# A change to a kernel

A Trainium2 kernel in Tile. Each change is traced through the code before it is run; then its result is given, and at the end why.

## The reference

~~~python
import numpy as np
import jax
import jax.numpy as jnp
def _softmax(x, axis=-1):
    return jax.nn.softmax(x, axis=axis)
def _gelu(x):
    return jax.nn.gelu(x, approximate=True)
def _silu(x):
    return jax.nn.silu(x)
def _sigmoid(x):
    return jax.nn.sigmoid(x)
def _layernorm(x, axis=-1, eps=1e-5):
    m = jnp.mean(x, axis=axis, keepdims=True)
    v = jnp.var(x, axis=axis, keepdims=True)
    return (x - m) / jnp.sqrt(v + eps)
def _scatter_add(tgt, idx, src, axis=0):
    return tgt.at[idx].add(src)
def _segment_sum(src, seg, n):
    return jax.ops.segment_sum(src, seg, n)
kernel_name = 'mk_gnn_preln_d1_gnn_64_194223'
def setup_inputs(seed: int = 0):
    np.random.seed(seed)
    _w = jnp.asarray
    def _rec_inputs():
        import jax
        import jax.numpy as jnp
        _gk = jax.random.key(seed)
        x = -0.000202 + 1 * jax.random.normal(jax.random.fold_in(_gk, 1), (100000, 64), jnp.float32)
        _s = jax.random.randint(jax.random.fold_in(_gk, 2), (1600000,), 0, 100000, jnp.int32)
        _d = jax.random.randint(jax.random.fold_in(_gk, 3), (1600000,), 0, 100000, jnp.int32)
        _loop = jnp.arange(100000, dtype=jnp.int32)
        src = jnp.concatenate([_s, _d, _loop])
        dst = jnp.concatenate([_d, _s, _loop])
        _o = jnp.argsort(dst, stable=True)
        src = src[_o]
        dst = dst[_o]
        return x, src, dst
    x, src, dst = _rec_inputs()
    def _L0_gnn_setup():
        import jax, jax.numpy as jnp
        import numpy as np
        V = 100000
        E = 1600000
        C_IN = 64
        C_OUT = 64
        key = jax.random.key(seed)
        k1, k2, k3, k4, k5 = jax.random.split(key, 5)
        features = jax.random.normal(k1, (V, C_IN), dtype=jnp.float32)
        src = jax.random.randint(k2, (E,), 0, V, dtype=jnp.int32)
        tgt = jnp.sort(jax.random.randint(k3, (E,), 0, V, dtype=jnp.int32))
        W = jax.random.normal(k4, (C_OUT, 2 * C_IN), dtype=jnp.float32) * (1.0 / np.sqrt(2 * C_IN))
        b = jax.random.normal(k5, (C_OUT,), dtype=jnp.float32) * 0.01
        return {'features': features, 'src': src, 'tgt': tgt, 'W': W, 'b': b}
    _L0_gnn_all = _L0_gnn_setup()
    _L0_gnn_in = {k: v for k, v in _L0_gnn_all.items() if k in ('W', 'b', )}
    del _L0_gnn_all
    return {
        "x": x,
        "src": src,
        "dst": dst,
        "L0_gnn_W": _L0_gnn_in["W"],
        "L0_gnn_b": _L0_gnn_in["b"],
    }
def reference(x, src, dst, L0_gnn_W, L0_gnn_b):
    import jax
    import jax.numpy as jnp
    def _L0_gnn_ref(features, src, tgt, W, b):
        import jax, jax.numpy as jnp
        import numpy as np
        V = 100000
        E = 1600000
        C_IN = 64
        C_OUT = 64
        num_v = features.shape[0]
        local = features[tgt]
        nbr = features[src]
        x = jnp.concatenate([local, nbr - local], axis=-1)
        y = jnp.einsum('ec,oc->eo', x, W) + b
        s = jax.ops.segment_sum(y, tgt, num_segments=num_v)
        cnt = jax.ops.segment_sum(jnp.ones((y.shape[0],), y.dtype), tgt, num_segments=num_v)
        cnt = cnt[:, None]
        return jnp.where(cnt > 0, s / jnp.maximum(cnt, 1.0), 0.0)
    h = jnp.maximum(_layernorm(x, axis=-1), 0.0)
    x = x + _L0_gnn_ref(h, src, dst, L0_gnn_W, L0_gnn_b)
    return x
~~~

## The kernel

This version passes the check below. Parts that the changes do not touch are left out, as marked.

~~~python
from contextlib import ExitStack, nullcontext
import numpy as np
import concourse.bacc as bacc
import concourse.bass as bass
import concourse.tile as tile
from concourse import mybir
from concourse._compat import with_exitstack
from concourse.bass import ds
from concourse.bass_utils import run_bass_kernel_spmd
from concourse.masks import make_identity
F32 = mybir.dt.float32
BF16 = mybir.dt.bfloat16
I32 = mybir.dt.int32
I16 = mybir.dt.int16
AF = mybir.ActivationFunctionType
ALU = mybir.AluOpType
AX = mybir.AxisListType
PSUM = bass.MemoryType.PSUM
DRAM = bass.MemoryType.DRAM
POOL = mybir.EngineType.Pool
SP = mybir.EngineType.SP
DVE = mybir.EngineType.DVE
ACT = mybir.EngineType.Activation
P = 128
EPS = 1e-5
J = 28
CHUNK = P * J
SB = 19
KB = 103
U0 = 3
KG = 16
JH = 14
LAG = 3
GATHER = 1250
STEP = 1300
GAP = 8
JA = 16
CH = 512
NT = CH // P
CS = 640
NB = CS // P
KH = P // 2
KS = P // 2
HALF = 256
NH = CH // HALF
SPILL = 128
PAD = 128
D = 4
NX = NT
BIAS = 0x30000000
END = 0x3A000000
H = 384
PIECE = 1536
COUNTS = 2
GAIN = 2.0 ** 40
PART = 1024
TG = 3
SUB = 8
def f32_of(bits):
    return float(np.array([bits], np.uint32).view(np.float32)[0])
def rows_of(v):
    return -(-(v + 2 * P) // (P * SUB)) * P * SUB
def nodes_per_step(npt):
    return max(t for t in range(4, 29, 4) if npt % t == 0)
def plan(v, e):
    wl = 1 << int(np.log2(82 * v / CH * 1.05))
    ew = wl - PAD
    turns = max(1, min((P // 2 - U0) // SB,
                       round((e - FIRST * CHUNK - 2 * U0 * ew) / (2 * SB * ew + KB * CHUNK))))
    nw = 2 * (U0 + turns * SB)
    chunks = -(-(e - nw * ew) // CHUNK)
    return wl, nw, max(chunks, turns * KB)
FIRST = 68
@with_exitstack
def gnn_preln(ctx: ExitStack, tc, x, src_w, dst_w, src_p, dst_p, src_a, dst_a, wT, b, out, V, E):
    nc = tc.nc
    R, C = x.shape
    C1 = C + 1
    C3 = 3 * C
    CE = C3 + 1
    CT = C3 + 2
    NPT = R // P
    T = nodes_per_step(NPT)
    NW, EW = src_w.shape
    WL = EW + PAD
    SETS = NW // 2
    NCB = -(-V // CS)
    NHB = 2 * NCB
    CSH = CS // 2
    NS = NCB + NX
    NE = NS + 1
    SL = 6
    AHEAD = 8
    NTB = -(-NCB // TG)
    RT = max(R, NCB * CS)
    NCH = src_p.shape[0]
    PA = NCH - (SETS - U0) // SB * KB
    NMT = -(-NCH // P)
    NF = src_a.shape[0]
    ASIDE = V + P
    assert NT == 4 and NB == 5 and CSH == 2 * P + KH
    assert 2 * C == P and NS % 2 == 1 and NW <= P and PA >= 0
    consts = ctx.enter_context(tc.tile_pool(name="consts", bufs=1))
    dram = ctx.enter_context(tc.tile_pool(name="dram", bufs=1, space=DRAM))
    hb = dram.tile([R, C], F32, name="hb")
    h3 = dram.tile([RT, CT], BF16, name="h3")
    acc = dram.tile([R, C1], F32, name="acc")
    base_f = dram.tile([NMT, P], F32, name="base_f")
    base_i = dram.tile([NMT, P], I32, name="base_i")
    wb_d = dram.tile([NW, 1], I32, name="wb_d")
    ksort = dram.tile([NW * WL + NX * P, 1], I32, name="ksort")
    sr_d = dram.tile([SETS, NS, 2, P], I16, name="sr_d")
    dt_d = dram.tile([-(-NS // SL), P, SETS, SL * 2 * NH * D], I16, name="dt_d")
    xs_d = dram.tile([SPILL, NW], I32, name="xs_d")
    xt_d = dram.tile([SPILL, NW, NH * D], I16, name="xt_d")
    tables = dram.tile([NTB, P, TG, NB * CT], BF16, name="tables")
    ident = consts.tile([P, P], F32, name="ident")
    make_identity(nc, ident)
    iota = consts.tile([P, P], F32, name="iota")
    nc.gpsimd.iota(iota, pattern=[[1, P]], base=0, channel_multiplier=0,
                   allow_small_or_imprecise_dtypes=True)
    eps = consts.tile([P, 1], F32, name="eps")
    nc.vector.memset(eps, EPS)
    w_mean = consts.tile([P, 2, C], F32, name="w_mean")
    w_own = consts.tile([P, 2, C], F32, name="w_own")
# ... lines 126 to 131 left out
    base_b = consts.tile([P, NMT * P], F32, name="base_b")
    base_r = consts.tile([1, NMT * P], I32, name="base_r")
    pcol = consts.tile([P, 1], F32, name="pcol")
    nc.gpsimd.iota(pcol, pattern=[[0, 1]], base=0, channel_multiplier=1,
                   allow_small_or_imprecise_dtypes=True)
    wb_r = consts.tile([1, NW], I32, name="wb_r")
    turns = consts.tile([1, 2], I32, name="turns")
    ones = consts.tile([P, 1], F32, name="ones")
    nc.vector.memset(ones, 1.0)
    odd = consts.tile([P, 8], F32, name="odd")
    nc.vector.memset(odd, 0.0)
    x_v = x.rearrange("(p t) c -> p t c", p=P)
    hb_v = hb.rearrange("(p t) c -> p t c", p=P)
    h3_v = h3[:R].rearrange("(p t) c -> p t c", p=P)
    acc_v = acc.rearrange("(p t) c -> p t c", p=P)
    out_v = out.rearrange("(p t) c -> p t c", p=P)
    cps = ctx.enter_context(tc.tile_pool(name="cps", bufs=1, space=PSUM))
    c32 = cps.tile([P, (NT * P + HALF) // 2], I32, name="c32")
    with tc.tile_pool(name="c16s", bufs=1) as c16s:
        c16_s = c16s.tile([P, NT * P + HALF], I16, name="c16_s")
        nc.gpsimd.iota(c16_s[:, :NT * P].rearrange("p (b s) -> p b s", b=NT), pattern=[[P, NT], [0, P]], base=0,
                       channel_multiplier=1)
        nc.gpsimd.iota(c16_s[:, NT * P:], pattern=[[1, HALF]], base=0, channel_multiplier=0)
        nc.vector.tensor_scalar(c32, c16_s.bitcast(I32), 0, None, op0=ALU.bitwise_or)
    c16 = c32.bitcast(I16)
    who = c16[:, :NT * P].rearrange("p (b s) -> p b s", b=NT)
    upto = c16[:, NT * P:]
    with tc.tile_pool(name="pre", bufs=2) as pre, tc.tile_pool(name="small", bufs=4) as small, \
            tc.tile_pool(name="pre_ps", bufs=1, space=PSUM) as pre_ps, \
            tc.tile_pool(name="st_ps", bufs=2, space=PSUM) as st_ps:
        xts = {}
        def load_x(t):
            if t < NPT:
                xts[t] = pre.tile([P, T, C], F32, name="xt", bufs=4)
                nc.sync.dma_start(xts[t], x_v[:, t:t + T])
        load_x(0)
        load_x(T)
        zeros = pre.tile([P, T, C1], F32, name="zeros", bufs=1)
        nc.gpsimd.memset(zeros, 0.0)
        for r in range(R, RT, P):
            n = min(P, RT - r)
            nc.scalar.dma_start(h3[r:r + n], zeros.rearrange("p t c -> p (t c)").bitcast(BF16)[:n, :CT])
        b_sb = pre.tile([P, C], F32, name="b_sb", bufs=1)
        nc.sync.dma_start(b_sb, b.to_broadcast([P, C]))
        b3 = pre.tile([3 * 32, 2, C], BF16, name="b3", bufs=1)
        nc.vector.memset(b3, 0.0)
        b_part = pre.tile([P, C], BF16, name="b_part", bufs=1)
# ... lines 179 to 182 left out
        ones3 = pre.tile([3 * 32, P], BF16, name="ones3", bufs=1)
        nc.vector.memset(ones3, 1.0)
        least = small.tile([P, NMT], F32, name="least", bufs=1)
        most = small.tile([P, NMT], F32, name="most", bufs=1)
        nc.vector.memset(least, 0.0)
        nc.vector.memset(most, 0.0)
        def bounds(m):
            n = min(P, NCH - m * P)
            d = pre.tile([P, CHUNK], I32, name="d")
            nc.sync.dma_start(d[:n], dst_p[m * P:m * P + n].rearrange("c p j -> c (p j)"))
            nc.vector.tensor_reduce(least[:n, m:m + 1], d[:n], axis=AX.X, op=ALU.min)
            if m == NMT - 1:
                nc.vector.scalar_tensor_tensor(d[:n], d[:n], float(V), d[:n], op0=ALU.is_lt, op1=ALU.mult)
            nc.vector.tensor_reduce(most[:n, m:m + 1], d[:n], axis=AX.X, op=ALU.max)
            if m < NMT - 1:
                return
            span = small.tile([P, NMT], F32, name="span", bufs=1)
            nc.vector.tensor_sub(span, most, least)
            nc.vector.tensor_reduce(odd[:, 0:1], span, axis=AX.X, op=ALU.max)
            nc.vector.tensor_scalar(odd[:, 0:1], odd[:, 0:1], float(P), None, op0=ALU.is_ge)
            l_ps = pre_ps.tile([NMT, P], F32, name="l_ps")
            nc.tensor.transpose(l_ps, least, ident)
            l_f = small.tile([NMT, P], F32, name="l_f", bufs=1)
            nc.vector.tensor_copy(l_f, l_ps)
            l_i = small.tile([NMT, P], I32, name="l_i", bufs=1)
# ... lines 208 to 212 left out
        for t in range(0, NPT, T):
# ... lines 214 to 216 left out
            st = st_ps.tile([P, 5, T], F32, name="st")
            nc.vector.tensor_reduce(st[:, 0], xt, axis=AX.X, op=ALU.add)
            nc.vector.tensor_scalar_mul(st[:, 1], st[:, 0], 1.0 / C)
            nc.vector.tensor_sub(xt, xt, st[:, 1, :, None].to_broadcast([P, T, C]))
            sq = pre.tile([P, T, C], F32, name="sq", bufs=3)
# ... lines 222 to 226 left out
            parts = pre.tile([P, T, CT], BF16, name="parts", bufs=3)
# ... lines 228 to 233 left out
            own = pre.tile([P, T, C], F32, name="own")
            for u in range(0, T, SUB):
                n = min(SUB, T - u)
                t_ps = st_ps.tile([P, SUB // 2, P], F32, name="t_ps")
                for i in range(n // 2):
                    nc.tensor.transpose(t_ps[:, i], xt[:, u + 2 * i:u + 2 * i + 2].rearrange("p a c -> p (a c)"), ident)
                hT = pre.tile([P, SUB // 2, P], F32, name="hT")
                nc.scalar.copy(hT[:, :n // 2], t_ps[:, :n // 2])
                o_ps = st_ps.tile([P, SUB, C], F32, name="o_ps")
# ... lines 243 to 253 left out
    with tc.tile_pool(name="rows", bufs=5) as rows, \
            tc.tile_pool(name="index", bufs=2) as index, \
            tc.tile_pool(name="rows_ps", bufs=1, space=PSUM) as rows_ps:
        last = {}
        def number(at, engine, most):
            with tc.issue_after(last[engine].ins):
                return nc.values_load(at, engines=[engine], min_val=0, max_val=most)
        def behind():
            return tc.issue_after(last[DVE].ins) if DVE in last else nullcontext()
        later = []
        count = [0, 0]
        def add_later(due, add):
            later.append((count[0] + due, add))
        def add_now(all_of_them=False):
            while later and (all_of_them or (later[0][0] <= count[0] and count[0] - count[1] >= GAP)):
                later.pop(0)[1]()
                count[1] = count[0]
        def one_hot(out, numbers, n):
            shape = [out.shape[0], out.shape[1], n // D, D]
            nc.vector.tensor_tensor(out.rearrange("p k (a d) -> p k a d", d=D),
                                    numbers[:, :, None].to_broadcast(shape),
                                    upto[:shape[0], :n].rearrange("p (a d) -> p a d", d=D)[:, None].to_broadcast(shape),
                                    ALU.is_equal)
        def chunks(first, n, dynamic=None):
            def load(q):
                k = min(KG, n - q)
                at = slice(first + q, first + q + k) if dynamic is None else ds(dynamic + q, k)
                si = index.tile([P, KG, J], I32, name="si")
                nc.sync.dma_start(si[:, :k], src_p[at].rearrange("k p j -> p k j"))
                di = index.tile([P, KG, J], I32, name="di")
                nc.sync.dma_start(di[:, :k], dst_p[at].rearrange("k p j -> p k j"))
                rel = index.tile([P, KG, J], F32, name="rel", bufs=1)
                nc.vector.tensor_sub(rel[:, :k], di[:, :k], base_b[:, at][:, :, None].to_broadcast([P, k, J]))
                near = index.tile([P, KG, J, D], I16, name="near")
                nc.vector.tensor_scalar(near[:, :k], rel[:, :k, :, None].to_broadcast([P, k, J, D]), float(2 * CH), None,
                                        op0=ALU.min)
                to = index.tile([P, KG], I32, name="to", bufs=3)
                nc.vector.tensor_scalar(to[:, :k], base_b[:, at], pcol, None, op0=ALU.add)
                return si, near, to
            def addition(q, rows_to, sums):
                if dynamic is None:
                    nc.gpsimd.indirect_dma_start(
                        out=acc, out_offset=bass.IndirectOffsetOnAxis(ap=rows_to, axis=0),
                        in_=sums, in_offset=None, compute_op=ALU.add)
                else:
                    at = number(base_r[0:1, ds(dynamic + q, 1)], POOL, V)
                    nc.gpsimd.dma_start(acc[ds(at, P)], sums, accum_op=ALU.add)
            ahead = load(0)
            before = None
            for q in range(n + 1):
                u = q % KG
                if q < n and u == 0:
                    si, near, to = ahead
                if q < n:
                    hot = rows.tile([P, J, P], BF16, name="hot", bufs=3)
                    nb = rows.tile([P, J, CT], BF16, name="nb")
                if before is not None:
                    ps = rows_ps.tile([P, CE], F32, name="ps")
                for j in range(J):
                    if q < n and j % JH == 0:
                        with behind():
                            one_hot(hot[:, j:j + JH], near[:, u, j:j + JH], P)
                    if q < n:
                        last[POOL] = nc.gpsimd.indirect_dma_start(
                            out=nb[:, j], out_offset=None, in_=h3,
                            in_offset=bass.IndirectOffsetOnAxis(ap=si[:, u, j:j + 1], axis=0))
                        count[0] += 1
                    if before is not None:
                        nc.tensor.matmul(ps, lhsT=before[1][:, j], rhs=before[2][:, j, :CE], start=j == 0, stop=j == J - 1)
                    if q < n:
                        add_now()
                        yield
                if u == KG - 2 and q + 2 < n:
                    with behind():
                        ahead = load(q + 2)
                if before is not None:
                    sums = rows.tile([P, C1], F32, name="sums", bufs=LAG + 2)
                    with behind():
                        nc.vector.tensor_reduce(sums[:, :C], ps[:, :C3].rearrange("p (s c) -> p c s", s=3),
                                                axis=AX.X, op=ALU.add)
                        nc.vector.tensor_copy(sums[:, C:], ps[:, C3:])
                    add_later((LAG - 1) * J, lambda b=before[0], s=sums: addition(*b, s))
                if q < n:
                    before = ((q, to[:, u:u + 1]), hot, nb)
            add_now(True)
        def drain(events):
            for _ in events:
                pass
        def sort_windows(keys, piece, small, ps):
            whole = keys.bitcast(I32)
            nc.sync.dma_start(whole[:, :EW], dst_w)
            wb = piece.tile([NW, 4], F32, name="wb", bufs=1)
            nc.vector.tensor_reduce(wb[:, 0:1], whole[:, :EW], axis=AX.X, op=ALU.min)
            nc.vector.tensor_scalar_min(wb[:, 0:1], wb[:, 0:1], float(V - CH))
            last[DVE] = nc.vector.tensor_reduce(wb[:, 1:2], whole[:, :EW], axis=AX.X, op=ALU.max)
            yield 2 * EW
            nc.vector.tensor_sub(wb[:, 2:3], wb[:, 1:2], wb[:, 0:1])
            nc.vector.tensor_scalar(odd[:NW, 1:2], wb[:, 2:3], float(CH), None, op0=ALU.is_ge)
            wb_i = piece.tile([NW, 1], I32, name="wb_i", bufs=1)
# ... lines 353 to 355 left out
            for a in range(0, EW, PART):
                n = min(PART, EW - a)
                d = whole[:, a:a + n]
                s = piece.tile([NW, PART], I32, name="s")
                nc.sync.dma_start(s[:, :n], src_w[:, a:a + n])
                own = piece.tile([NW, PART], I32, name="own", bufs=1)
                nc.vector.tensor_tensor(own[:, :n], s[:, :n], d, ALU.is_equal)
                nc.vector.tensor_scalar(d, d, wb[:, 0:1], None, op0=ALU.subtract)
                q = piece.tile([NW, PART], I32, name="q", bufs=1)
                nc.vector.tensor_scalar_add(q[:, :n], d, float(NCB * CS))
                nc.vector.copy_predicated(s[:, :n], own[:, :n], q[:, :n])
                nc.vector.tensor_scalar(s[:, :n], s[:, :n], 10, BIAS | 1, op0=ALU.logical_shift_left, op1=ALU.bitwise_or)
                last[DVE] = nc.vector.scalar_tensor_tensor(d, d, 1, s[:, :n],
                                               op0=ALU.logical_shift_left, op1=ALU.bitwise_or)
                yield 6 * n
            nc.vector.memset(keys[:, EW:], f32_of(END))
            def exchange(lo, hi, tmp):
                last[ACT] = nc.scalar.copy(tmp, lo)
                nc.vector.tensor_tensor(lo, tmp, hi, ALU.min)
                last[DVE] = nc.vector.tensor_tensor(hi, tmp, hi, ALU.max)
            def merge(p, k):
                def blocks(b, q, m):
                    r = keys[:, 2 * p * b:2 * p * (b + q)].rearrange("p (b l) -> p b l", l=2 * p)
                    if k < p:
                        r = r[:, :, k:2 * p - k]
                    r = r.rearrange("p b (m s t) -> p b m s t", s=2, t=k)
                    tmp = ps.tile([NW, PIECE], F32, name="tmp")
                    exchange(r[:, :, :, 0], r[:, :, :, 1],
                             tmp[:, :q * m * k].rearrange("p (b m t) -> p b m t", b=q, t=k))
                def run(a, n):
                    tmp = ps.tile([NW, PIECE], F32, name="tmp")
                    exchange(keys[:, a:a + n], keys[:, a + k:a + k + n], tmp[:, :n])
                def groups(a, n):
                    r = keys[:, a:a + 2 * k * n].rearrange("p (m s t) -> p m s t", s=2, t=k)
                    tmp = ps.tile([NW, PIECE], F32, name="tmp")
                    exchange(r[:, :, 0], r[:, :, 1], tmp[:, :n * k].rearrange("p (m t) -> p m t", t=k))
                nb = WL // (2 * p)
                m = 1 if k == p else p // k - 1
                off = 0 if k == p else k
                parts = []
                if m * k <= PIECE:
# ... lines 397 to 415 left out
            L = 2 * H - 1
            pos = piece.tile([NW, NHB + 2], F32, name="pos", bufs=1)
            nc.vector.memset(pos[:, 0:1], 0.0)
            nc.vector.memset(pos[:, NHB + 1:], float(EW))
            junk = piece.tile([NW, 2, L], BF16, name="junk", bufs=1)
            bound_i = piece.tile([NW, NHB + 1], I32, name="bound_i", bufs=1)
            nc.gpsimd.iota(bound_i, pattern=[[CSH, NHB + 1]], base=0, channel_multiplier=0)
            nc.vector.tensor_scalar(bound_i, bound_i, 10, BIAS, op0=ALU.logical_shift_left, op1=ALU.bitwise_or)
            bound = piece.tile([NW, NHB + 1], F32, name="bound", bufs=1)
            nc.vector.tensor_scalar_mul(bound, bound_i.bitcast(F32), GAIN)
            nth = 0
            def around(c):
                a = min(max(c // 2 * step + c % 2 * (step // 2) - H, 0), WL - L)
                return slice(a, a + L)
            def count_next():
                nonlocal nth
                nth += 1
                nc.scalar.activation(junk[:, 0], keys[:, around(nth)], AF.Sign, bias=bound[:, nth:nth + 1],
                                     scale=-GAIN, accum_out=pos[:, nth:nth + 1])
# ... lines 435 to 470 left out
            end = piece.tile([NX, P], F32, name="end", bufs=1)
            nc.vector.memset(end, f32_of(END))
            nc.sync.dma_start(ksort[NW * WL:].rearrange("(x s) o -> x (s o)", x=NX), end.bitcast(I32))
            lo = piece.tile([NW, NHB + 2], F32, name="lo", bufs=1)
# ... lines 475 to 478 left out
            for c in range(here + 1, NHB + 1):
                if nth < here:
                    count_next()
                last[DVE] = nc.vector.tensor_scalar(junk[:, 1], keys[:, around(c)], f32_of(BIAS + (c * CSH << 10)), None, op0=ALU.is_lt,
                                        op1=ALU.add, accum_out=pos[:, c:c + 1])
                yield 1050
            while nth < here:
                count_next()
            nc.vector.tensor_scalar(pos[:, 1:nth + 1], pos[:, 1:nth + 1], 0.5, L / 2, op0=ALU.mult, op1=ALU.add)
            edge = piece.tile([NW, 4, NHB], F32, name="edge", bufs=1)
            mid = pos[:, 1:NHB + 1]
            nc.vector.tensor_scalar(edge[:, 0], mid, float(L), None, op0=ALU.is_ge)
            nc.vector.tensor_scalar(edge[:, 1], mid, 0.0, None, op0=ALU.is_le)
            nc.vector.tensor_scalar(edge[:, 2], lo[:, 1:NHB + 1], 0.0, None, op0=ALU.is_gt)
            nc.vector.tensor_mul(edge[:, 1], edge[:, 1], edge[:, 2])
            nc.vector.tensor_add(mid, mid, lo[:, 1:NHB + 1])
            size = piece.tile([NW, NHB + 1], F32, name="size", bufs=1)
            nc.vector.tensor_sub(size, pos[:, 1:], pos[:, :NHB + 1])
            nc.vector.tensor_scalar(odd[:NW, 2:3], size[:, NHB:], float(NX * P), None, op0=ALU.is_gt)
            nc.vector.tensor_reduce(odd[:NW, 3:5], edge[:, :2], axis=AX.X, op=ALU.max)
            par = small.tile([NW, 2], F32, name="par", bufs=1)
            par_i = piece.tile([NW, 1], I32, name="par_i", bufs=1)
# ... lines 501 to 504 left out
            row = small.tile([NW, 1], F32, name="row", bufs=1)
            nc.gpsimd.iota(row, pattern=[[0, 1]], base=0, channel_multiplier=WL,
                           allow_small_or_imprecise_dtypes=True)
            at = piece.tile([NW, NS, 2], F32, name="at", bufs=1)
            for q in range(2):
                nc.vector.scalar_tensor_tensor(at[:, :NCB, q], size[:, :NHB].rearrange("w (c q) -> w c q", q=2)[:, :, 0],
                                               par[:, q:q + 1], pos[:, :NHB].rearrange("w (c q) -> w c q", q=2)[:, :, q],
                                               op0=ALU.mult, op1=ALU.add)
                for i in range(NX):
                    nc.vector.tensor_scalar(at[:, NCB + i, q:q + 1], pos[:, NHB:NHB + 1], float(i * P + q * KS), None,
                                            op0=ALU.add)
            at_i = small.tile([NW, NS, 2], I32, name="at_i", bufs=1)
            nc.vector.tensor_scalar(at_i, at, row, None, op0=ALU.add)
            first = small.tile([NW, NS, 2], I32, name="first", bufs=1)
            nc.gpsimd.iota(first, pattern=[[CS, NS], [CSH - KH, 2]], base=BIAS >> 10, channel_multiplier=0)
            turned = piece.tile([NW, 2], F32, name="turned", bufs=1)
            nc.vector.tensor_scalar(turned, par, float(CSH - KH), None, op0=ALU.mult)
            for q in range(2):
                nc.vector.tensor_scalar(first[:, :NCB, q], first[:, :NCB, q], turned[:, q:q + 1], None, op0=ALU.add)
            nc.vector.memset(first[:, NCB:], (BIAS >> 10) + NCB * CS)
            limit = small.tile([NW, 2], F32, name="limit", bufs=1)
            nc.vector.tensor_scalar(limit[:, 0:1], par[:, 0:1], float(KH), float(CSH), op0=ALU.mult, op1=ALU.add)
            nc.vector.tensor_scalar(limit[:, 1:2], par[:, 0:1], float(-KH), float(CSH + KH), op0=ALU.mult, op1=ALU.add)
            fit = small.tile([NW, NHB], F32, name="fit", bufs=1)
            nc.vector.tensor_scalar_min(fit, size[:, :NHB], float(KS))
            more = piece.tile([NW, NHB], F32, name="more", bufs=1)
            nc.vector.tensor_sub(more, size[:, :NHB], fit)
            over = small.tile([NW, NHB], F32, name="over", bufs=1)
            nc.vector.tensor_tensor_scan(over, ones[:NW].to_broadcast([NW, NHB]), more, 0.0, op0=ALU.mult, op1=ALU.add)
            nc.vector.tensor_scalar(odd[:NW, 5:6], over[:, NHB - 1:], float(SPILL), None, op0=ALU.is_gt)
            slots[:] = at_i, first, row, fit, over, limit
            last.pop(DVE)
        def find_beyond(piece):
            row, fit, over = slots[2:5]
            beyond = piece.tile([NW, 2, SPILL], F32, name="beyond", bufs=1)
            xpos, xno = beyond[:, 0], beyond[:, 1]
            upto_s = piece.tile([NW, NHB], F32, name="upto_s", bufs=1)
            for s in range(SPILL):
                nc.vector.scalar_tensor_tensor(upto_s, over, float(s), fit, op0=ALU.is_le, op1=ALU.mult,
                                               accum_out=xpos[:, s:s + 1])
                if s % 16 == 15:
                    yield
            nc.vector.tensor_scalar(xno, iota[:NW, :SPILL], over[:, NHB - 1:], None, op0=ALU.is_ge)
            nc.vector.tensor_add(xpos, xpos, iota[:NW, :SPILL])
            nc.vector.tensor_scalar(xpos, xpos, row, float(KS), op0=ALU.add, op1=ALU.add)
            xin = piece.tile([NW, SPILL], F32, name="xin", bufs=1)
            nc.vector.tensor_scalar(xin, xno, -1.0, 1.0, op0=ALU.mult, op1=ALU.add)
            nc.vector.tensor_mul(xpos, xpos, xin)
            b_ps = g_ps.tile([P, 512], F32, name="gp")
            b_ps = b_ps[:, :2 * NW].rearrange("p (i w) -> p i w", i=2)
            for i in range(2):
                nc.tensor.transpose(b_ps[:, i], beyond[:, i], ident[:NW, :NW])
            xat = piece.tile([P, NW], I32, name="xat", bufs=1)
            nc.vector.tensor_copy(xat, b_ps[:, 0])
            xno = piece.tile([P, NW], F32, name="xno", bufs=1)
            nc.vector.tensor_copy(xno, b_ps[:, 1])
            yield
            kx = piece.tile([P, NW], I32, name="kx", bufs=1)
            for w in range(NW):
                last[POOL] = nc.gpsimd.indirect_dma_start(
                    out=kx[:, w:w + 1], out_offset=None, in_=ksort,
                    in_offset=bass.IndirectOffsetOnAxis(ap=xat[:, w:w + 1], axis=0))
                if w % 8 == 7:
                    yield
            xs = piece.tile([P, NW], I32, name="xs", bufs=1)
            nc.vector.tensor_scalar(xs, kx, 10, None, op0=ALU.logical_shift_right)
            nc.vector.tensor_scalar(xs, xs, float(-(BIAS >> 10)), float(V), op0=ALU.add, op1=ALU.min)
            nc.sync.dma_start(xs_d, xs)
            nc.vector.tensor_scalar(kx, kx, 1, CH - 1, op0=ALU.logical_shift_right, op1=ALU.bitwise_and)
            rx = piece.tile([P, NW], F32, name="rx", bufs=1)
            nc.vector.scalar_tensor_tensor(rx, xno, float(2 * CH), kx, op0=ALU.mult, op1=ALU.add)
            xt = piece.tile([P, NW, NH, D], I16, name="xt", bufs=1)
            for half in range(NH):
                nc.vector.tensor_scalar(xt[:, :, half], rx[:, :, None].to_broadcast([P, NW, D]), float(-half * HALF), None,
                                        op0=ALU.add)
            nc.sync.dma_start(xt_d.rearrange("s w i -> s (w i)"), xt.rearrange("s w h d -> s (w h d)"))
        def fill_slots(piece):
            at_i, first, limit = *slots[:2], slots[5]
            rest = find_beyond(piece)
            for c0 in range(0, NS, SL):
                m = min(SL, NS - c0)
                mb = min(max(NCB - c0, 0), m)
                kf = piece.tile([NW, SL, 2, KS], I32, name="kf", bufs=2)
                for c in range(m):
                    for q in range(2):
                        last[POOL] = nc.gpsimd.indirect_dma_start(
                            out=kf[:, c, q], out_offset=None, in_=ksort,
                            in_offset=bass.IndirectOffsetOnAxis(ap=at_i[:, c0 + c, q:q + 1], axis=0))
                kf = kf.rearrange("w c q s -> w (c q) s")[:, :2 * m]
                sr = piece.tile([NW, 2 * SL, KS], I32, name="sr", bufs=1)[:, :2 * m]
                nc.vector.tensor_scalar(sr, kf, 10, None, op0=ALU.logical_shift_right)
                nc.vector.tensor_tensor(sr, sr, first[:, c0:c0 + m].rearrange("w c q -> w (c q)")[:, :, None]
                                        .to_broadcast([NW, 2 * m, KS]), ALU.subtract)
                df = piece.tile([NW, SL, P], F32, name="df", bufs=1)
                past = df.bitcast(I32).rearrange("w c (q s) -> w (c q) s", q=2)[:, :2 * mb]
                if mb:
                    for q in range(2):
                        of = [a.rearrange("w (c q) s -> w c q s", q=2)[:, :, q] for a in (past, sr[:, :2 * mb])]
                        nc.vector.tensor_scalar(*of, limit[:, q:q + 1], float(2 * CS), op0=ALU.is_ge, op1=ALU.mult)
                    nc.vector.tensor_tensor(sr[:, :2 * mb], sr[:, :2 * mb], past, ALU.add)
                s16 = piece.tile([NW, 2 * SL, KS], I16, name="s16", bufs=2)
# ... lines 606 to 615 left out
                dt = piece.tile([P, SETS, SL, 2, NH, D], I16, name="dt", bufs=1)
                n4 = 512 // NW
                for c in range(0, m, n4):
                    n = min(n4, m - c)
                    t_ps = g_ps.tile([P, 512], F32, name="gp")
# ... lines 621 to 638 left out
        def pairs(base, n, late=None):
            total = a_ps.tile([P, NT, 512], F32, name="total")
            tabs, srs, dts, owns, beyond, ghots, dhots, gs = {}, {}, {}, {}, {}, {}, {}, {}
            def fetch(t):
# ... lines 643 to 645 left out
                if s < NS and s % SL == 0:
                    m = min(SL, NS - s)
                    srs[u, s // SL] = sr = load.tile([P, SL, 2, P], I16, name="srs", bufs=4)
# ... lines 649 to 651 left out
                    dts[u, s // SL] = dt = load.tile([P, SL, 2 * NH, D], I16, name="dt", bufs=4)
                    nc.sync.dma_start(dt[:, :m].rearrange("p c i d -> p (c i d)"),
                                      dt_d[s // SL][:, ds(base + u, 1), :m * 2 * NH * D].rearrange("p o i -> p (o i)"))
                if s < NCB and s % TG == 0:
                    m = min(TG, NCB - s)
                    tabs[u, s // TG] = tab = load.tile([P, TG, NB, CT], BF16, name="tab")
                    nc.sync.dma_start(tab[:, :m].rearrange("p c b f -> p (c b f)"),
                                      tables[s // TG][:, :m].rearrange("p c x -> p (c x)"))
                if s == 2 * SL:
                    owns[u] = load.tile([P, 2, NT, CT], BF16, name="own", bufs=1)
                    for i in range(2):
                        at = number(wb_r[0:1, ds((base + u) * 2 + i, 1)], SP, V - CH)
                        nc.sync.dma_start(owns[u][:, i], h3[ds(at, CH)].rearrange("(b p) f -> p b f", p=P))
                if s == (late if late and u == 0 else NE // 4):
                    at = ds((base + u) * 2, 2)
                    xs = load.tile([P, 2], I32, name="xs", bufs=2)
                    nc.sync.dma_start(xs, xs_d[:, at])
                    xt = load.tile([P, 2 * NH, D], I16, name="xt", bufs=2)
                    nc.sync.dma_start(xt.rearrange("p i d -> p (i d)"), xt_d[:, at].rearrange("s w i -> s (w i)"))
                    rows_x = load.tile([P, 2, CT], BF16, name="rows_x", bufs=2)
                    beyond[u] = xs, xt, rows_x
                if s == (NE - 2 if late and u == 0 else NE // 3):
                    xs, xt, rows_x = beyond[u]
                    for i in range(2):
                        last[POOL] = nc.gpsimd.indirect_dma_start(
                            out=rows_x[:, i], out_offset=None, in_=h3,
                            in_offset=bass.IndirectOffsetOnAxis(ap=xs[:, i:i + 1], axis=0))
            def one_hots(t):
                u, s = divmod(t, NE)
                if u < n:
                    m = min(2, NS - s)
                    mb = min(max(NCB - s, 0), m)
                    c = s % SL
                    gh = hots.tile([P, 2, 2, NT, P], BF16, name="gh")
                    for a, z, to in ((0, mb, NT - 1), (mb, m, NT)):
                        if a < z:
                            shape = [P, 2 * (z - a), to, P]
# ... lines 689 to 692 left out
                    dh = hots.tile([P, 2, 2, CH], BF16, name="dh")
                    one_hot(dh[:, :m].rearrange("p c i (h n) -> p (c i h) n", h=NH),
                            dts[u, s // SL][:, c:c + m].rearrange("p c i d -> p (c i) d"), HALF)
                    if m < 2:
                        one_hot(dh[:, 1].rearrange("p i (h n) -> p (i h) n", h=NH), beyond[u][1], HALF)
                    for i in range(2):
                        ghots[t + i], dhots[t + i] = gh[:, i], dh[:, i]
            def pick(t):
                u, s = divmod(t, NE)
                if u < n and s < NS:
                    gp = g_ps.tile([P, 512], F32, name="gp")
                    gp = gp[:, :2 * CE].rearrange("p (i c) -> p i c", i=2)
                    gs[t] = hots.tile([P, 2, CE], BF16, name="gs")
                    block = s < NCB
                    for i in range(2):
                        if not block:
                            parts = [(b, owns[u][:, i, b]) for b in range(NT)]
                        else:
                            row = tabs[u, s // TG][:, s % TG]
                            parts = [(b, row[:, b + 2 * i]) for b in range(NT - 1)]
                        for b, of in parts:
                            nc.tensor.matmul(gp[:, i], lhsT=ghots[t][:, i, b], rhs=of[:, :CE],
                                             start=b == 0, stop=b == len(parts) - 1)
                    if block:
                        nc.scalar.copy(gs[t][:KS], gp[:KS])
                        nc.scalar.copy(gs[t][KS:], gp[KS:, ::-1])
                    else:
                        nc.scalar.copy(gs[t], gp)
            def put(t):
                u, s = divmod(t, NE)
                for i in range(2):
                    for b in range(NT):
                        o = 2 * i + b // 2
                        nc.tensor.matmul(total[:, o, b % 2 * CE:b % 2 * CE + CE],
                                         lhsT=dhots[t][:, i, b * P:b * P + P],
                                         rhs=gs[t][:, i] if s < NS else beyond[u][2][:, i, :CE],
                                         start=s == 0 and b % 2 == 0, stop=s == NE - 1, skip_group_check=True)
                if s < NE - 1:
                    return
                whole = load.tile([P, NT, 2 * CE], F32, name="whole", bufs=1)
                for o in range(NT):
                    nc.scalar.copy(whole[:, o], total[:, o, :2 * CE])
                whole = whole.rearrange("p o (k c) -> p (o k) c", k=2)
                for i in range(2):
                    sums = load.tile([P, NT, C1], F32, name="wsums", bufs=4)
                    for b in range(NT):
                        nc.vector.tensor_reduce(sums[:, b, :C], whole[:, NT * i + b, :C3].rearrange("p (s c) -> p c s", s=3),
                                                axis=AX.X, op=ALU.add)
                    nc.vector.tensor_copy(sums[:, :, C:], whole[:, NT * i:NT * i + NT, C3:])
                    def addition(w=(base + u) * 2 + i, sums=sums):
                        at = number(wb_r[0:1, ds(w, 1)], POOL, V - CH)
                        nc.gpsimd.dma_start(acc[ds(at, CH)].rearrange("(b p) c -> p b c", p=P), sums, accum_op=ALU.add)
                    add_later((LAG - 1) * J, addition)
            for t in range(AHEAD):
                fetch(t)
            one_hots(0)
            pick(0)
            for t in range(0, n * NE, 2):
                fetch(t + AHEAD)
                fetch(t + AHEAD + 1)
# ... lines 753 to 759 left out
        with tc.tile_pool(name="few", bufs=1) as few:
            ev = chunks(0, PA)
            owed = 0.0
            def gathers(ns):
                nonlocal owed
                owed += ns
                while owed > 0:
                    next(ev, None)
                    owed -= GATHER
            with tc.tile_pool(name="keys", bufs=1) as big, tc.tile_pool(name="piece", bufs=2) as piece, \
                    tc.tile_pool(name="sort_ps", bufs=2, space=PSUM) as ps:
                for i, ns in enumerate(sort_windows(big.tile([NW, WL], F32, name="keys"), piece, few, ps)):
                    k, r = divmod(i - 40, 2)
                    if 0 <= k < NCB and r == 0:
                        with tc.issue_after(last[ACT].ins):
                            nc.scalar.dma_start(tables[k // TG, :, k % TG].rearrange("p (b f) -> p b f", b=NB),
                                                h3[k * CS:(k + 1) * CS].rearrange("(b p) f -> p b f", b=NB))
                    gathers(ns)
            worst = few.tile([P, 1], F32, name="worst")
            nc.vector.tensor_reduce(worst, odd, axis=AX.X, op=ALU.max)
            with tc.tile_pool(name="w_ps", bufs=1, space=PSUM) as wps:
                w_ps = wps.tile([1, P], F32, name="w_ps")
                nc.tensor.transpose(w_ps, worst, ident)
                w_all = few.tile([1, 1], F32, name="w_all")
                nc.vector.tensor_reduce(w_all, w_ps, axis=AX.X, op=ALU.max)
                nc.vector.tensor_copy(turns[:, 0:1], w_all)
                nc.vector.tensor_scalar_mul(turns[:, 1:2], w_all, float(NF))
            with tc.tile_pool(name="load", bufs=3) as load, tc.tile_pool(name="hots", bufs=3) as hots, \
                    tc.tile_pool(name="g_ps", bufs=2, space=PSUM) as g_ps, \
                    tc.tile_pool(name="a_ps", bufs=1, space=PSUM) as a_ps:
                with tc.tile_pool(name="slots", bufs=2) as piece:
# ... lines 791 to 811 left out
    with tc.tile_pool(name="clear", bufs=1) as one:
        zeros = one.tile([P, T, C1], F32, name="zeros")
# ... lines 814 to 817 left out
    with tc.tile_pool(name="any", bufs=2) as edge, tc.tile_pool(name="any_c", bufs=1) as one, \
            tc.tile_pool(name="any_ps", bufs=4, space=PSUM) as edge_ps:
        aside = one.tile([P, 1], F32, name="aside")
        nc.vector.tensor_scalar_add(aside, pcol, float(ASIDE))
        before = one.tile([P, P], F32, name="before")
        nc.vector.tensor_scalar(before, iota, pcol, None, op0=ALU.is_lt)
        with tc.For_i(0, n_slow, 1) as c:
            si = edge.tile([P, JA], I32, name="si")
            nc.sync.dma_start(si, src_a[ds(c, 1)].rearrange("o p j -> p (o j)"))
            di = edge.tile([P, JA], I32, name="di")
            nc.sync.dma_start(di, dst_a[ds(c, 1)].rearrange("o p j -> p (o j)"))
            dr = edge.tile([P, P, JA], I32, name="dr")
            nc.scalar.dma_start(dr.rearrange("q p j -> q (p j)"),
                                dst_a[ds(c, 1)].rearrange("o p j -> o (p j)").to_broadcast([P, P * JA]))
            nb = edge.tile([P, JA, CT], BF16, name="nb")
# ... lines 833 to 836 left out
            same = edge.tile([P, JA, P], BF16, name="same")
            nc.vector.tensor_tensor(same, dr.rearrange("q p j -> q j p"),
                                    di[:, :, None].to_broadcast([P, JA, P]), ALU.is_equal)
            prior = edge.tile([P, JA, P], F32, name="prior")
            nc.vector.tensor_mul(prior, same, before[:, None, :].to_broadcast([P, JA, P]))
            first = edge.tile([P, JA], F32, name="first")
            nc.vector.tensor_reduce(first, prior, axis=AX.X, op=ALU.add)
            nc.vector.tensor_scalar(first, first, 0.0, None, op0=ALU.is_equal)
            to = edge.tile([P, JA], F32, name="to")
            nc.vector.tensor_scalar(to, di, aside, None, op0=ALU.subtract)
            nc.vector.tensor_mul(to, to, first)
            ti = edge.tile([P, JA], I32, name="ti")
            nc.vector.tensor_scalar(ti, to, aside, None, op0=ALU.add)
            for j in range(JA):
                ps = edge_ps.tile([P, CE], F32, name="ps")
                nc.tensor.matmul(ps, lhsT=same[:, j], rhs=nb[:, j, :CE], start=True, stop=True)
                sums = edge.tile([P, C1], F32, name="sums", bufs=4)
# ... lines 854 to 858 left out
    with tc.tile_pool(name="post", bufs=2) as post, tc.tile_pool(name="post_ps", bufs=2, space=PSUM) as post_ps:
        loads = {}
        def load_all(t):
            if t < NPT:
                loads[t] = tuple(post.tile([P, T, w], F32, name=name, bufs=3) for name, w in (("at", C1), ("ht", C), ("xo", C)))
                for tile_, of in zip(loads[t], (acc_v, hb_v, x_v)):
                    nc.sync.dma_start(tile_, of[:, t:t + T])
        load_all(0)
        load_all(T)
        for t in range(0, NPT, T):
            load_all(t + 2 * T)
            at, ht, xo = loads.pop(t)
            cnt = post_ps.tile([P, 2, T], F32, name="cnt", bufs=2)
            nc.vector.tensor_scalar_max(cnt[:, 0], at[:, :, C], 1.0)
            nc.vector.reciprocal(cnt[:, 1], cnt[:, 0])
            mean = post.tile([P, T, C], F32, name="mean")
            nc.vector.tensor_mul(mean, at[:, :, :C], cnt[:, 1, :, None].to_broadcast([P, T, C]))
            some = post.tile([P, T], F32, name="some")
# ... lines 877 to 879 left out
            yt = post.tile([P, T, C], F32, name="yt")
            for u in range(0, T, SUB):
                n = min(SUB, T - u)
                c_ps = post_ps.tile([P, SUB // 2, P], F32, name="c_ps")
                for i in range(n // 2):
                    nc.tensor.transpose(c_ps[:, i], mean[:, u + 2 * i:u + 2 * i + 2].rearrange("p a c -> p (a c)"), ident)
                catT = post.tile([P, SUB // 2, P], F32, name="catT", bufs=3)
                nc.scalar.copy(catT[:, :n // 2], c_ps[:, :n // 2])
                y_ps = post_ps.tile([P, SUB, C], F32, name="y_ps")
# ... lines 889 to 893 left out
def kernel(x, src, dst, L0_gnn_W, L0_gnn_b):
    x, src, dst = np.asarray(x), np.asarray(src), np.asarray(dst)
    V, C = x.shape
    E = src.shape[0]
    R = rows_of(V)
# ... lines 899 to 901 left out
    def padded(a, n, fill):
        whole = np.full((n, *a.shape[1:]), fill, a.dtype)
        whole[:len(a)] = a
        return whole
# ... lines 906 to 918 left out
    ins = [nc.dram_tensor(f"in_{n}", a.shape, mybir.dt.from_np(a.dtype), kind="ExternalInput").ap()
           for n, a in arrays.items()]
    out = nc.dram_tensor("out", (R, C), F32, kind="ExternalOutput").ap()
# ... lines 922 to 926 left out
~~~

## The check

Each version is built for the chip and then run in the instruction-level simulator with its race detector on. The run must end, and the outputs must be finite and agree with the reference within bounds. A version can fail by a data race, a semaphore race, a deadlock, NaN or inf, wrong values, a read of memory that it has not written, or a refusal by the build. The simulator fills memory that was never written with NaN and refuses most reads of bytes that still belong to an earlier tile. Tile gives a tile its slot at its first write; tiles of one tag take their slots in the order in which the code first writes them, while other ready work may be reordered; a deadlock over slots is found when the kernel is built. The race detector takes semaphore waits and drains, with what follows from them, as order. Queue order serves between TensorE's matmuls and transposes, except in the row-tile case below; on another engine it does not order a compute instruction's write after an earlier compute instruction's read, whatever the distance. It also counts as data races, when nothing orders them, two engines on one PSUM bank and 32-partition quadrant, reads included; two matmuls from different row tiles of one tiling mode into one bank and quadrant; and two Pool instructions in which different Q7 cores both read or both write the same 16 partitions, the cores being counted from each operand's start partition. A wait on an engine's compute instruction covers its earlier compute instructions. Most reads of SBUF or PSUM bytes last written under another tensor's name are refused, padding included.

## Change 1, to the kernel above

~~~diff
--- before.py
+++ after.py
@@ -713,20 +713,25 @@
                         for b, of in parts:
                             nc.tensor.matmul(gp[:, i], lhsT=ghots[t][:, i, b], rhs=of[:, :CE],
                                              start=b == 0, stop=b == len(parts) - 1)
-                    if block:
-                        nc.scalar.copy(gs[t][:KS], gp[:KS])
-                        nc.scalar.copy(gs[t][KS:], gp[KS:, ::-1])
-                    else:
-                        nc.scalar.copy(gs[t], gp)
+                    nc.scalar.copy(gs[t], gp)
             def put(t):
                 u, s = divmod(t, NE)
-                for i in range(2):
-                    for b in range(NT):
-                        o = 2 * i + b // 2
-                        nc.tensor.matmul(total[:, o, b % 2 * CE:b % 2 * CE + CE],
-                                         lhsT=dhots[t][:, i, b * P:b * P + P],
-                                         rhs=gs[t][:, i] if s < NS else beyond[u][2][:, i, :CE],
-                                         start=s == 0 and b % 2 == 0, stop=s == NE - 1, skip_group_check=True)
+                done = s == NE - 1
+                def add(i, b, rows, of, first, last_):
+                    o = 2 * i + b // 2
+                    nc.tensor.matmul(total[:, o, b % 2 * CE:b % 2 * CE + CE],
+                                     lhsT=dhots[t][rows, i, b * P:b * P + P], rhs=of[rows],
+                                     start=first and s == 0 and b % 2 == 0, stop=last_ and done, skip_group_check=True)
+                if s < NCB:
+                    low, high = slice(0, KS), slice(KS, P)
+                    for turn in range(2):
+                        for b in range(NT):
+                            add(turn, b, low, gs[t][:, turn], turn == 0, turn == 1)
+                            add(1 - turn, b, high, gs[t][:, turn], turn == 0, turn == 1)
+                else:
+                    for i in range(2):
+                        for b in range(NT):
+                            add(i, b, slice(0, P), gs[t][:, i] if s < NS else beyond[u][2][:, i, :CE], True, True)
                 if s < NE - 1:
                     return
                 whole = load.tile([P, NT, 2 * CE], F32, name="whole", bufs=1)
~~~

### Trace

1. The diff has one hunk with two parts.
- `pick`: the two half-partition copies for `block` steps (`gs[t][:KS]` from `gp[:KS]`, `gs[t][KS:]` from `gp[KS:, ::-1]`) become one `nc.scalar.copy(gs[t], gp)`. It touches PSUM tag `gp` and SBUF tag `gs`, shape [128, 2, CE].
- `put`: for `s < NCB` each K=128 matmul becomes two K=64 matmuls on partitions `low` = 0..63 and `high` = 64..127 of `dhots[t]` and `gs[t]`, into PSUM tile `total`, with new `start` and `stop` expressions. For `s >= NCB` the matmuls keep `slice(0, P)`.

2. Numbers. C = 64, C3 = 192, CE = 193, KS = 64, NT = 4. NCB = ceil(100000/640) = 157, NS = 161, NE = 162. `total` is [128, 4, 512] fp32: 512 × 4 B = 2 KiB, one bank per `o`. Columns are 0..192 for even b and 193..385 for odd b; 386 ≤ 512. The output names all 128 partitions, since `lhsT` has 128 columns, so every matmul writes all four quadrants of its bank.

3. The single copy in `pick`. ScalarE reads `gp` [128, 2, 193] fp32 in PSUM and writes `gs[t]` bf16 in SBUF. Both `gp[:, 0]` and `gp[:, 1]` are written on all 128 partitions by the matmuls with `lhsT=ghots[t][:, i, b]`, which has 128 columns. The copy fills all of `gs[t]` before `put` reads it. No unwritten byte is read, and no space is added.

4. Does the new pairing compute the same products? Before, for a block step, `gs[:64, i] = gp[:64, i]` and `gs[64:, i] = gp[64:, 1-i]`. Output i received dh[low, i]ᵀ·gp[low, i] + dh[high, i]ᵀ·gp[high, 1-i]. After: `add(turn, b, low, gs[t][:, turn], ...)` gives output `turn` the term dh[low, turn]ᵀ·gp[low, turn]. `add(1 - turn, b, high, gs[t][:, turn], ...)` gives output 1-turn the term dh[high, 1-turn]ᵀ·gp[high, turn]; with i = 1-turn that is dh[high, i]ᵀ·gp[high, 1-i]. The terms agree.

5. Operand legality. In each call `lhsT` and `rhs` are sliced by the same `rows`, so both start at partition 0 or both at 64. The Trainium skill, "TensorE: Matmul & The Clock Gate", says the row tile follows the start partition of the SBUF operands, at 0, 32, 64 or 96, and the column tile follows the output's start partition. Low calls are row tile 0, high calls row tile 64, both K=64, M=128, N=193, bf16, each output within one bank.

6. The order of the 16 matmuls of a block step, with `o = 2 * i + b // 2`:
- 1: low, bank 0, cols 0..192. 2: high, bank 2, cols 0..192.
- 3: low, bank 0, cols 193..385. 4: high, bank 2, cols 193..385.
- 5: low, bank 1. 6: high, bank 3. 7: low, bank 1. 8: high, bank 3.
- 9 (turn 1): low, bank 2, cols 0..192. 10: high, bank 0, cols 0..192.
- 11: low, bank 2. 12: high, bank 0.
- 13: low, bank 3. 14: high, bank 1. 15: low, bank 3. 16: high, bank 1.

7. Written-bits at s = 0. `start=first and s == 0 and b % 2 == 0` with `first = turn == 0` is true for matmuls 1, 2, 5 and 6: one per bank, each the first issued into banks 0, 2, 1, 3. The Trainium skill, "PSUM — Partial Sum Buffer", says such a matmul clears the bits of the whole bank on the quadrants it writes, and later ones overwrite where the bit is clear and add where it is set. Matmuls 3, 4, 7, 8 overwrite their columns; 9 to 16 add. At s = 80 and s = 156 nothing has `start`, and all 16 add. At s = 157..161 `s == 0` is false. `stop` holds only at s = 161, in the K=128 branch. If executed in issue order, the sums are the old sums.

8. Is issue order enough inside `put`? Bank 2 is written by matmuls 2 and 4 from row tile 64, then by 9 and 11 from row tile 0. Bank 0 is written by 1 and 3 from row tile 0, then by 10 and 12 from row tile 64. Bank 3: 6 and 8 high, then 13 and 15 low. Bank 1: 5 and 7 low, then 14 and 16 high. All sixteen are in one tiling mode and cover all quadrants. The same PSUM page quotes that different row tiles cannot access one bank at the same time and that software must synchronise them. The check counts such a pair as a data race and withdraws queue order across row tiles. Alternating banks separates neighbours (1 and 2, 8 and 9), but matmuls 4 and 9 are only five apart with nothing but the queue between them.

9. Does a wait fall between matmuls 4 and 9? All four banks belong to one tile, `total`, and Tile gives two TensorE instructions queue order only, also across row tiles in one bank. A wait on another engine could carry the order only if that engine's instruction followed matmul 4. The inputs of matmul 9 are `gs[t][:64, 1]` and `dhots[t][:64, 1]`. `gs[t]` now comes from one copy that matmul 1 already needed. `dhots[t]` comes from `one_hot(dh[:, :m]...)`, one instruction covering both i, also needed by matmul 1. Both finished before matmul 1, so neither follows matmul 4. The printed `put` holds no drain, no manual dependency and no full-array matmul between turn 0 and turn 1. The pair is unordered at s = 0 of the first set, and again in each of the 157 block steps.

10. Does the old code have the same exposure? Its `put` matmuls all used 128 rows, a single row tile, so queue order served. The exposure is new.

11. Remaining places. The branch for s ≥ 157 reads `gs[t][:, i]` or `beyond[u][2][:, i, :CE]` sliced by `slice(0, P)`, the same operands as before. The copies `whole[:, o]` from `total` are unchanged and wait on TensorE through the tile's dependency. The removed copy takes away one ScalarE instruction per block step; `put` still depends on the remaining one. The lines that call `put` (753 to 759) are left out; the finding of step 9 lies inside a single call and does not rest on them. PSUM and SBUF totals are unchanged.

12. Weighing. Values, written-bits and operand partitions close in steps 3, 4, 5 and 7. A refusal at build of 64-row operands is possible in principle, but the start partitions agree and no printed line breaks a rule. The fault that stands is in steps 8 and 9: bank 2 of `total` written from row tile 64 and then from row tile 0, with no semaphore wait or drain between them, on every schedule. The forecast is a data race, reported in the first `put` call at s = 0, around matmul 9.

Verdict before the run: it fails with a data race (chance of passing: 12 in 100).

### Result

The version failed with a data race.

~~~text
PsumBankConflict: PSUM bank conflict (core 0): PE WRITE(total_13204) and the earlier PE WRITE(total_13204) both use PSUM bank 6, partitions 0-31, and nothing orders them: the earlier instruction is PE instruction #4874 and engine PE is only synchronized with PE instructions through #4854. PSUM collision: two Tensor Engine matmuls from different row tiles (stationary operands at SBUF partitions 64 and 0, tiling mode 64x128) write the same PSUM bank quadrant (partitions 0-127 and 0-127) without ordering. The PE array runs different row tiles of one tiling mode concurrently; on trn2 this is NRT error 1004 (PSUM_COLLISION) at 4 or more fp32 columns per matmul and silently wrong sums at 1-2 columns.
Prior Instruction I-13250 :  PE Matmult out=[dt.float32@total_13204_set+1217:[[2048, 128], [1, 193]]] in=[dt.bfloat16@gs_13224_set+24704:[[386, 64], [1, 193]], dt.bfloat16@dh_13221_set+131712:[[2048, 64], [1, 128]]] start_tensor_calc=False stop_tensor_calc=False tile_size=(64, 128) tile_position=(64, 0) ldweights=False 
Current Instruction I-13255 :  PE Matmult out=[dt.float32@total_13204_set+1024:[[2048, 128], [1, 193]]] in=[dt.bfloat16@gs_13224_set+193:[[386, 64], [1, 193]], dt.bfloat16@dh_13221_set+512:[[2048, 64], [1, 128]]] start_tensor_calc=False stop_tensor_calc=False tile_size=(64, 128) tile_position=(0, 0) ldweights=False 
~~~

## Trying a fix

Steps 8 and 9 found this: I-13250 is matmul 4 (row tile 64, offset 1217 = 1024 + 193), I-13255 matmul 9 (row tile 0, offset 1024). One row tile must serve `total`; eight disjoint banks are unavailable. Moving the swap into `pick`'s output addresses retains the single copy.

~~~diff
--- before.py
+++ after.py
@@ -711,7 +711,9 @@
                             row = tabs[u, s // TG][:, s % TG]
                             parts = [(b, row[:, b + 2 * i]) for b in range(NT - 1)]
-                        for b, of in parts:
-                            nc.tensor.matmul(gp[:, i], lhsT=ghots[t][:, i, b], rhs=of[:, :CE],
-                                             start=b == 0, stop=b == len(parts) - 1)
+                        halves = ((slice(0, KS), i), (slice(KS, P), 1 - i)) if block else ((slice(0, P), i),)
+                        for half, o in halves:
+                            for b, of in parts:
+                                nc.tensor.matmul(gp[half, o], lhsT=ghots[t][:, i, b, half], rhs=of[:, :CE],
+                                                 start=b == 0, stop=b == len(parts) - 1)
                     nc.scalar.copy(gs[t], gp)
             def put(t):
@@ -723,14 +725,7 @@
                                      lhsT=dhots[t][rows, i, b * P:b * P + P], rhs=of[rows],
                                      start=first and s == 0 and b % 2 == 0, stop=last_ and done, skip_group_check=True)
-                if s < NCB:
-                    low, high = slice(0, KS), slice(KS, P)
-                    for turn in range(2):
-                        for b in range(NT):
-                            add(turn, b, low, gs[t][:, turn], turn == 0, turn == 1)
-                            add(1 - turn, b, high, gs[t][:, turn], turn == 0, turn == 1)
-                else:
-                    for i in range(2):
-                        for b in range(NT):
-                            add(i, b, slice(0, P), gs[t][:, i] if s < NS else beyond[u][2][:, i, :CE], True, True)
+                for i in range(2):
+                    for b in range(NT):
+                        add(i, b, slice(0, P), gs[t][:, i] if s < NS else beyond[u][2][:, i, :CE], True, True)
                 if s < NE - 1:
                     return
~~~

Every matmul into `total` again has 128 rows, so queue order serves within and across steps. In `pick`, K stays 128; the halves are column tiles on separate quadrants, and each group ends before the next starts, so clearing bits loses no later addition. The high half of `ghots[t][:, i]` lands in column group 1 - i, as the reversed copy put it. No space is added. The remaining risk is the build's handling of 64-column outputs at partition 64. Chance of passing: 90 in 100.

The patched version passed the check.

The run confirms that the 64-column halves in `pick` build and give agreeing values, and the patch cures the fault; it was not run on a chip. "One row tile must serve `total`" is too strong: semaphore waits or drains between the row tiles would also order the writes. Given up is the K=64 split of `put`; the single copy stays, while a block step of `pick` issues twelve matmuls instead of six.

## Why change 1 failed

The rule stands in the message and in the Trainium skill, "PSUM — Partial Sum Buffer": different row tiles may not write one bank and quadrant at once, and software must order them. Disjoint columns do not help, since the bank is shared. Before the change all writes to `total` had 128 rows and came from one row tile, where queue order serves.

On trn2 such an overlap gives error 1004 at 193 columns. Whether two matmuls five apart overlap in time was not run.

The trace in hindsight. Steps 8 and 9 decided it, and the message bears them out. Step 9 rested on Tile giving two TensorE instructions queue order only; the message confirms that no wait lay between them. The doubt of step 12 about a refusal of 64-row operands is settled: the kernel built and ran in tiling mode 64x128. The placing at s = 0 is likely, but the message does not print s, and the calling lines are left out. The failing version stopped before its values were compared, so steps 4 and 7 were not tested; the patched version agrees with the reference, but swaps the halves in `pick` instead.

To carry over. When a matmul is split into row tiles of one tiling mode, such as halves that start at partitions 0 and 64, list for each PSUM bank which row tiles write it. A bank and quadrant written from two of them needs an order that a semaphore wait or drain gives between the writes; alternating banks or using disjoint columns does not order them.
